# A change to a kernel

A Trainium2 kernel in raw Bass. Each change is traced through the code before it is run; then its result is given, and at the end why.

## The inputs

The reference program's inputs, by name, type and shape:

~~~text
L0_attn_hidden_states: float32 [4, 256, 512]
L0_attn_q_codes: int32 [512, 4096]
L0_attn_q_scales: float32 [4, 4096]
L0_attn_k_codes: int32 [512, 1024]
L0_attn_k_scales: float32 [4, 1024]
L0_attn_v_codes: int32 [512, 1024]
L0_attn_v_scales: float32 [4, 1024]
L0_attn_o_codes: int32 [4096, 512]
L0_attn_o_scales: float32 [32, 512]
L0_ffn_W_gate: float16 [1792, 512]
L0_ffn_W_up: float16 [1792, 512]
L0_ffn_W_down: float16 [512, 1792]
~~~

## The kernel

This version passes the check below. Parts that the changes do not touch are left out, as marked.

~~~python
from contextlib import ExitStack
import concourse.bass as bass
from concourse import mybir
F32 = mybir.dt.float32
F32R = mybir.dt.float32r
F16 = mybir.dt.float16
I32 = mybir.dt.int32
ALU = mybir.AluOpType
ACT = mybir.ActivationFunctionType
P = 128
BATCH, SEQ, HID = 4, 256, 512
TOK = BATCH * SEQ
TT = TOK // P
KT = HID // P
NH, NKV = 32, 8
HPG = NH // NKV
FFN = 1792
MT = FFN // P
MH = MT // 2
# ... lines 20 to 25 stand in the diff
EPS = 1e-5
OFFSET = -8.0
# ... lines 28 to 34 stand in the diff
        def sem(name):
            return whole.enter_context(nc.semaphore(name))
        def sb(name, shape, dt, ctx=whole):
# ... lines 38 to 53 stand in the diff
        ident = sb("ident", [P, P], F32)
        bn = sb("bn", [P, TT, 6], F32)
        mv = sb("mv", [P, TT, 2], F32)
# ... lines 57 to 62 left out
        d_id, d_const = sem("d_id"), sem("d_const")
# ... lines 64 to 66 left out
        d_kw, d_qw, d_oc, d_os = sem("d_kw"), sem("d_qw"), sem("d_oc"), sem("d_os")
        d_gu, d_wd = sem("d_gu"), sem("d_wd")
        d_out = sem("d_out")
        ln_bn, ln_mv, ln_var, ln_sqrt, ln_chain = sem("ln_bn"), sem("ln_mv"), sem("ln_var"), sem("ln_sqrt"), sem("ln_chain")
        ln_xn, ln_t, ln_hi, ln_lo = sem("ln_xn"), sem("ln_t"), sem("ln_hi"), sem("ln_lo")
        vw_prod, vw_hi, vw_lo = sem("vw_prod"), sem("vw_hi"), sem("vw_lo")
# ... lines 73 to 78 stand in the diff
        t_mm, t_hi, t_lo = sem("t_mm"), sem("t_hi"), sem("t_lo")
        pv_mm, pv_hi, pv_lo = sem("pv_mm"), sem("pv_hi"), sem("pv_lo")
        o_mm, o_add = sem("o_mm"), sem("o_add")
        f_wcast, f_gu, f_sg, f_h, f_hi, f_lo, f_dcast, f_dn, f_add = (
            sem(n) for n in ("f_wcast", "f_gu", "f_sg", "f_h", "f_hi", "f_lo", "f_dcast", "f_dn", "f_add"))
# ... lines 84 to 87 left out
        def after_step(g, s):
            return STEPS * g + (s + 1)
        def after_unit(g, half, w):
            return 2 * UNITS * g + (UNITS * half + w + 1)
        def after_weight(g, w):
# ... lines 93 to 106 stand in the diff
                body(g, False, False)
            body(NKV - 1, False, True)
        def earlier(g):
            return not (isinstance(g, int) and g == 0)
        q_codes = sb("q_codes", [P, HPG, KT, P], I32)
        q_scale = sb("q_scale", [P, HPG, KT, P], F32)
        o_codes = sb("o_codes", [P, HPG, HID], I32)
        o_scale = sb("o_scale", [P, HPG, HID], F32)
        gate_16 = [b.bitcast(F16)[:, 0:MH * KT * P].rearrange("p (m k c) -> p m k c", m=MH, k=KT)
                   for b in (q_codes[:].rearrange("p h k d -> p (h k d)"), q_scale[:].rearrange("p h k d -> p (h k d)"))]
        up_16 = [b.bitcast(F16)[:, 0:MH * KT * P].rearrange("p (m k c) -> p m k c", m=MH, k=KT)
# ... lines 118 to 125 stand in the diff
        def stats_dve(dve, n, part):
            def aggregate(t):
                dve.wait_ge(ln_bn, TT * n + t + 1)
# ... lines 129 to 165 left out
        def xn_lo_dve(dve, n, part, banks):
            for t in tiles(part):
                dve.wait_ge(ln_hi, TT * n + t + 1)
                hi, lo = xn_hi[:, :, t * P:(t + 1) * P], xn_lo[:, :, t * P:(t + 1) * P]
                dve.tensor_tensor(lo, banks[t % len(banks)][:].rearrange("p (k c) -> p k c", k=KT), f(hi),
                                  ALU.subtract).then_inc(ln_lo, 1)
        def xn_hi_act(act, n, part, banks):
            for t in tiles(part):
                act.wait_ge(ln_t, TT * n + t + 1)
                act.activation(xn_hi[:, :, t * P:(t + 1) * P],
                               banks[t % len(banks)][:].rearrange("p (k c) -> p k c", k=KT), ACT.Copy).then_inc(ln_hi, 1)
        def xn_pe(pe, n, part, rows, banks):
            for t in tiles(part):
                pe.wait_ge(ln_xn, TT * n + t + 1)
                if t >= len(banks):
                    pe.wait_ge(ln_lo, TT * n + t - len(banks) + 1)
                for k in range(KT):
                    last = pe.transpose(banks[t % len(banks)][:, k * P:(k + 1) * P],
                                        rows[t % len(rows)][:, k * P:(k + 1) * P], ident[:])
                last.then_inc(ln_t, 1)
# ... lines 186 to 190 left out
        def gate_up(pe, n):
            half = slice(n // MT * HALF, (n // MT + 1) * HALF)
            for a, banks in enumerate((ps_gate, ps_up)):
                pe.wait_ge(f_wcast, 2 * n + a + 1)
                if n % MT == 0:
                    pe.wait_ge(ln_lo, TT + TP * (n // MT + 1))
                if n >= 2:
                    pe.wait_ge(f_h, n - 1)
                for k in range(KT):
                    for part in (xn_hi, xn_lo):
                        mm = pe.matmul(banks[n % 2][:], gu_w[n % 2][:, a, k, :], part[:, k, half],
                                       start=(k == 0 and part is xn_hi), stop=(k == KT - 1 and part is xn_lo))
                mm.then_inc(f_gu, 1)
# ... lines 204 to 212 stand in the diff
        sin_sb = sba("sin_sb", [P, SEQ], F32)
        mask = sba("mask", [P, SEQ], F32)
# ... lines 215 to 223 left out
        at_hi = sba("at_hi", [P, 2, HPG, SEQ], F32R)
        at_lo = sba("at_lo", [P, 2, HPG, SEQ], F32R)
# ... lines 226 to 229 left out
        v_out_hi = [q_hi[:, i, 1, :] for i in range(4)]
        v_out_lo = [q_lo[:, i, 1, :] for i in range(4)]
        prob_rows = [p[:].rearrange("p j c -> p (j c)")[:, 0:HID] for p in prob]
        rows_1 = [prob_rows + [rot[0][:], rot[1][:]],
                  prob_rows + [k_codes[:].bitcast(F32).rearrange("p k d -> p (k d)"), k_scale_row]]
# ... lines 235 to 237 left out
        def w_bufs(w):
            if w == 0:
                return k_codes[:], k_scale[:], wk_hi[:], wk_lo[:]
            return q_codes[:, w - 1], q_scale[:, w - 1], wq_hi[:, w - 1], wq_lo[:, w - 1]
# ... lines 242 to 244 left out
            return q_hi[:, w - 1, half, :], q_lo[:, w - 1, half, :]
        def twice(table):
# ... lines 247 to 253 stand in the diff
            def _(sp):
# ... lines 255 to 267 stand in the diff
                    sp.dma_start(o_scale[:].rearrange("p h n -> p (h n)"),
                                 os_[bass.ds(g, 1)].rearrange("g n -> (g n)").partition_broadcast(P)).then_inc(d_os, 16)
                def load_v(g, b):
                    for dst, src in ((vg_hi, v_hi_d), (vg_lo, v_lo_d)):
                        sp.dma_start(f(dst[:, 2 * b:2 * b + 2, :]),
                                     src[bass.ds(g, 1), 2 * b:2 * b + 2].rearrange("g t p d -> p (g t) d")).then_inc(d_vin[b], 16)
                def load_vw(c):
                    sp.dma_start(vw_codes[c], vc[c]).then_inc(d_vw[c], 16)
                    sp.dma_start(vw_prods[c], vs[c].partition_broadcast(P)).then_inc(d_vw[c], 16)
# ... lines 277 to 282 stand in the diff
                load_vw(0)
                sp.wait_ge(w_lo, UNITS)
                load_vw(1)
                sp.wait_ge(vw_lo, KT)
# ... lines 287 to 299 left out
                for i in range(4):
                    sp.wait_ge(d_vout[i], 32 * 4)
                def body(g, first, last):
# ... lines 303 to 308 stand in the diff
                        sp.wait_ge(pv_mm, after_step(g, 0) - 1)
                        load_v(g, BATCH - 1)
                    if not last:
                        sp.wait_ge(o_lo_p, 2 * g + 2)
                        sp.wait_ge(o_lo_v, 2 * g + 2)
# ... lines 314 to 321 left out
                sp.wait_ge(o_lo_p, 2 * NKV)
                sp.wait_ge(o_lo_v, 2 * NKV)
                for a in range(2):
                    sp.dma_start(up_16[a].rearrange("p m k c -> p (m k c)"), wu[a]).then_inc(d_gu, 16)
            @block.scalar
# ... lines 327 to 339 stand in the diff
                    if earlier(g):
# ... lines 341 to 401 stand in the diff
                                for i in range(2):
                                    p = prob[s % 2][:, j, cols[i]]
# ... lines 404 to 412 stand in the diff
                            act.wait_ge(o_prod, HPG * g + HPG)
                            if not first:
# ... lines 415 to 422 stand in the diff
                def lo_part(out, full, hi):
                    return dve.tensor_tensor(out, full, f(hi), ALU.subtract)
                def product(codes, scale):
                    return dve.scalar_tensor_tensor(out=scale, in0=codes, scalar=OFFSET, in1=scale, op0=ALU.add, op1=ALU.mult)
# ... lines 427 to 451 stand in the diff
                        product(vw_codes[c][:, vw_cols(k)], vw_prods[c][:, vw_cols(k)]).then_inc(vw_prod, 1)
                def v_weights_lo(c):
                    for k in range(KT):
                        dve.wait_ge(vw_hi, KT * c + k + 1)
                        lo_part(vw_lo_sb[c][:, vw_cols(k)], vw_prods[c][:, vw_cols(k)], vw_hi_sb[c][:, vw_cols(k)]).then_inc(vw_lo, 1)
                stats_dve(dve, 0, 0)
# ... lines 458 to 507 stand in the diff
                                    dve.wait_ge(t_mm, after_head(g, s - 2, j))
                                dve.wait_ge(s_mm, after_head(g, s, j))
# ... lines 510 to 520 left out
                        if (not first or s >= 1) and s - 1 < STEPS:
                            for j in range(2):
                                dve.wait_ge(t_hi, after_head(g, s - 1, j))
                                lo_part(pt_lo[:, j, :], ps_t[j][:, 0:TRI], pt_hi[:, j, :]).then_inc(t_lo, 1)
                        if s == 3:
# ... lines 526 to 538 stand in the diff
                                dve.reciprocal(rinv[:, s % 2, 2 * j:2 * j + 2], rsum[:, s % 2, 2 * j:2 * j + 2]).then_inc(s_inv, 1)
                            for j in range(2):
                                dve.wait_ge(s_inv, after_head(g, s, j))
                                for i in range(2):
# ... lines 543 to 607 stand in the diff
            @block.tensor
            def _(pe):
                def three(out, a_hi, a_lo, b_hi, b_lo, first, last):
                    pe.matmul(out, a_hi, b_hi, start=first, stop=False)
                    pe.matmul(out, a_hi, b_lo, start=False, stop=False)
# ... lines 613 to 639 stand in the diff
                        if t == 0:
                            pe.wait_ge(vw_lo, KT * c + k + 1)
                        tok, wc = slice(t * P, (t + 1) * P), vw_cols(k)
# ... lines 643 to 652 stand in the diff
                            pe.wait_ge(o_lo_p, 2 * gw + 2)
# ... lines 654 to 660 stand in the diff
                    b = s // 2
                    half, at = b // 2, (b % 2) * SEQ
                    for j in range(2):
# ... lines 664 to 669 left out
                        for i in range(2):
                            q, kk = slice(at + i * P, at + (i + 1) * P), slice(at, at + (i + 1) * P)
                            mm = three(ps_s[j][:, cols[i]], q_hi[:, h, half, q], q_lo[:, h, half, q],
                                       k_hi[:, half, kk], k_lo[:, half, kk], True, True)
                        mm.then_inc(s_mm, 1)
                def transposes(g, s, first):
                    for j in range(2):
# ... lines 677 to 679 left out
                        for n in range(3):
                            mm = pe.transpose(ps_t[j][:, n * P:(n + 1) * P], prob[s % 2][:, j, n * P:(n + 1) * P], ident[:])
                        mm.then_inc(t_mm, 1)
                def values(g, s, first):
# ... lines 684 to 696 stand in the diff
                def body(g, first, last):
                    for s in range(STEPS + (3 if last else 0)):
                        if s < STEPS:
                            scores(g, s, first)
                        if (not first or s >= 1) and s - 1 < STEPS:
                            if s == 0:
# ... lines 703 to 711 stand in the diff
                                values(g - 1, STEPS - 1, False)
# ... lines 713 to 724 stand in the diff
        wd_32 = sb("wd_32", [P, MT, HID], F32R)
        h_hi = sb("h_hi", [P, MT, HALF], F32R)
# ... lines 727 to 729 left out
        with nc.Block() as block:
            @block.sync
            def _(sp):
# ... lines 733 to 738 left out
            def _(act):
# ... lines 740 to 745 left out
                for n in range(NHALF * MT):
# ... lines 747 to 751 left out
                    act.activation(sg[n % 2][:], ps_gate[n % 2][:], ACT.Silu).then_inc(f_sg, 1)
# ... lines 753 to 759 stand in the diff
                dve.wait_ge(o_add, TT * NKV)
# ... lines 761 to 775 left out
                for n in range(NHALF * MT):
# ... lines 777 to 780 left out
                    hidden(n)
# ... lines 782 to 788 stand in the diff
            @block.gpsimd
            def _(pool):
# ... lines 791 to 798 left out
            def _(pe):
                for n in range(NHALF * MT):
                    hf = n // MT
# ... lines 802 to 808 stand in the diff
                    for t in tiles(hf):
                        if t >= 2:
                            pe.wait_ge(f_add, t - 1)
                        for m in range(MT):
                            if t == TP * hf:
                                pe.wait_ge(f_lo, MT * hf + m + 1)
                            for part in (h_hi, h_lo):
                                mm = pe.matmul(ps_dn[t % 2][:], part[:, m, (t % TP) * P:(t % TP + 1) * P], wd_32[:, m, :],
                                               start=(m == 0 and part is h_hi), stop=(m == MT - 1 and part is h_lo))
                        mm.then_inc(f_dn, 1)
def kernel(**inputs):
# ... lines 820 to 822 left out
    a = {n.removeprefix("L0_attn_").removeprefix("L0_ffn_"): np.asarray(v) for n, v in inputs.items()}
# ... lines 824 to 832 stand in the diff
    o_s = a["o_scales"].reshape(NKV, -1)
# ... lines 834 to 838 left out
    cos = np.concatenate([np.cos(angle)] * 2).astype(np.float32)
    sin = np.concatenate([-np.sin(angle), np.sin(angle)]).astype(np.float32)
# ... lines 841 to 847 stand in the diff
    arrays = {n: np.ascontiguousarray(v) for n, v in arrays.items()}
# ... lines 849 to 854 left out
~~~

## The check

Each version is built for the chip and then run in the instruction-level simulator with its race detector on. The run must end, and the outputs must be finite and agree with the reference within bounds. A version can fail by a data race, a semaphore race, a deadlock, NaN or inf, wrong values, a read of memory that it has not written, or a refusal by the build. The simulator fills memory that was never written with NaN and refuses most reads of bytes that still belong to an earlier tile.

## Change 1, to the kernel above

~~~diff
--- before.py
+++ after.py
@@ -20,6 +20,7 @@
 HALF = 512
 NHALF = TOK // HALF
 STEPS = 2 * BATCH
+EX = 2
 UNITS = 1 + HPG
 TRI = P + SEQ
 SCALE = P ** -0.5
@@ -28,7 +29,7 @@
 MASKED = -3.0e38
 def f(ap):
     return ap.bitcast(F32)
-def layer_kernel(nc, x, qc, qs, kc, ks, vc, vs, oc, os_, wg, wu, wd, rope_cos, rope_sin, causal, eye, out):
+def layer_kernel(nc, x, qc, qs, kc, ks, es, vc, vs, oc, os_, wg, wu, wd, rope_cos, rope_sin, causal, eye, out):
     v_hi_d = nc.dram_tensor("v_hi_scratch", (NKV, TT, P, P), F32, kind="Internal").ap()
     v_lo_d = nc.dram_tensor("v_lo_scratch", (NKV, TT, P, P), F32, kind="Internal").ap()
     with ExitStack() as whole:
@@ -38,16 +39,15 @@
             return ctx.enter_context(nc.sbuf_tensor(name, shape, dt))
         def bank(name):
             return whole.enter_context(nc.psum_tensor(name, [P, HALF], F32))
-        ps_unit = [bank(f"ps_unit{i}") for i in range(2)]
+        ps_unit = [bank(f"ps_unit{i}") for i in range(1 + EX)]
         ps_s = [bank(f"ps_s{i}") for i in range(2)]
         ps_t = [bank(f"ps_t{i}") for i in range(2)]
-        ps_pv = bank("ps_pv")
-        ps_o = bank("ps_o")
+        ps_po = bank("ps_po")
         acc = sb("acc", [P, TT, HID], F32)
         xn_hi = sb("xn_hi", [P, KT, TOK], F32R)
         xn_lo = sb("xn_lo", [P, KT, TOK], F32R)
         rot = [sb(f"rot{i}", [P, HALF], F32) for i in range(2)]
-        rot_a = sb("rot_a", [P, HALF], F32)
+        tot = [sb(f"tot{i}", [P, HALF], F32) for i in range(2)]
         k_codes = sb("k_codes", [P, KT, P], I32)
         k_scale = sb("k_scale", [P, KT, P], F32)
         wq_hi = sb("wq_hi", [P, HPG, KT, P], F32R)
@@ -73,6 +73,8 @@
         v_mm, v_hi, v_lo = sem("v_mm"), sem("v_hi"), sem("v_lo")
         w_prod, w_hi, w_lo = sem("w_prod"), sem("w_hi"), sem("w_lo")
         o_prod, o_hi, o_lo_p, o_lo_v = sem("o_prod"), sem("o_hi"), sem("o_lo_p"), sem("o_lo_v")
+        d_es, e_copy = sem("d_es"), sem("e_copy")
+        u_base, u_acc = sem("u_base"), sem("u_acc")
         u_mm, u_swap, u_cos, u_sin, u_rot, u_hi, u_lo = (sem(n) for n in ("u_mm", "u_swap", "u_cos", "u_sin", "u_rot", "u_hi", "u_lo"))
         s_mm, s_max, s_neg, s_exp, s_inv, s_nrm = (sem(n) for n in ("s_mm", "s_max", "s_neg", "s_exp", "s_inv", "s_nrm"))
         s_seen = sem("s_seen")
@@ -93,14 +95,19 @@
             return UNITS * g + (w + 1)
         def after_out(g, b, i):
             return TT * g + (2 * b + i + 1)
-        def units_of(s, last):
-            if s >= STEPS:
-                return []
-            if s < 4:
-                return ([(0, 1, 0)] if s == 0 else []) + [(0, 1, 1 + s)]
-            return [] if last else ([(1, 0, 0)] if s == 4 else []) + [(1, 0, 1 + s - 4)]
+        def issued(s, first, last):
+            if s < 0:
+                return [] if first else {-1: [(0, 1, 0)], -2: [(0, 0, 3), (0, 0, 4)]}[s]
+            if s < 3:
+                return {0: [(0, 1, 1)], 1: [(0, 1, 2)], 2: [(0, 1, 3), (0, 1, 4)]}[s]
+            return [] if last or s >= STEPS else {3: [(1, 0, 0)], 4: [(1, 0, 1)], 5: [(1, 0, 2)], 6: [(1, 0, 3), (1, 0, 4)],
+                                                  7: [(1, 1, 0)]}[s]
+        def late(s, first, last):
+            return issued(s - 1, first, last)[-1:]
+        def mid(s, first, last):
+            return issued(s, first, last)[:-1] if s >= 0 else []
         def weights_of(s, last):
-            return [] if last else {1: [0], 3: [1], 4: [2], 5: [3], 6: [4]}.get(s, [])
+            return [] if last else {1: [0], 2: [1], 3: [2], 4: [3], 5: [4]}.get(s, [])
         def groups(eng, body):
             body(0, True, False)
             with eng.Fori(1, NKV - 1) as g:
@@ -118,8 +125,9 @@
                  for b in (o_codes[:].rearrange("p h n -> p (h n)"), o_scale[:].rearrange("p h n -> p (h n)"))]
         gu_w = [wq_hi[:, 2 * i:2 * i + 2] for i in range(2)]
         k_scale_row = k_scale[:].rearrange("p k d -> p (k d)")
-        rows_2 = [rot[0][:], rot[1][:], rot_a[:], k_scale_row]
-        four_banks = ps_t + [ps_pv, ps_o]
+        rows_2 = [rot[0][:], rot[1][:], tot[0][:], tot[1][:]]
+        banks_1 = ps_t + ps_s
+        banks_2 = [ps_unit, ps_t + [ps_po, ps_unit[2]]]
         TP = TT // 2
         def tiles(part):
             return range(TP * part, TP * part + TP)
@@ -204,9 +212,11 @@
         attn_scope = whole.enter_context(ExitStack())
         def sba(name, shape, dt):
             return sb(name, shape, dt, attn_scope)
-        wq_lo = sba("wq_lo", [P, HPG, KT, P], F32R)
+        wq_lo = sba("wq_lo", [P, HPG, KT - EX, P], F32R)
         wk_hi = sba("wk_hi", [P, KT, P], F32R)
-        wk_lo = sba("wk_lo", [P, KT, P], F32R)
+        wk_lo = sba("wk_lo", [P, KT - EX, P], F32R)
+        e_next = sba("e_next", [P, UNITS, EX], F32)
+        e_scale = sba("e_scale", [P, UNITS, EX], F32)
         wo_hi = sba("wo_hi", [P, HPG, HID], F32R)
         wo_lo = sba("wo_lo", [P, HPG, HID], F32R)
         cos_sb = sba("cos_sb", [P, SEQ], F32)
@@ -247,7 +257,7 @@
             return table[:].rearrange("p (a s) -> p a s", a=1).broadcast_to([P, 2, SEQ])
         def two(ap):
             return ap.rearrange("p (a s) -> p a s", a=2)
-        def unit_slot(half, w):
+        def slot(half, w):
             return (UNITS * half + w) % 2
         with nc.Block() as block:
             @block.sync
@@ -255,13 +265,16 @@
                 def load_x(part):
                     for t in tiles(part):
                         sp.dma_start(acc[:, t, :], x[t]).then_inc(d_x[t], 16)
+                def load_e(g):
+                    sp.dma_start(e_next[:].rearrange("p w k -> p (w k)"),
+                                 es[bass.ds(g, 1)].rearrange("g p n -> (g p) n")).then_inc(d_es, 16)
                 def load_kq(g):
                     sp.dma_start(k_codes[:], kc[bass.ds(g, 1)].rearrange("g p k d -> (g p) k d")).then_inc(d_kw, 16)
-                    sp.dma_start(k_scale[:].rearrange("p k d -> p (k d)"),
+                    sp.dma_start(k_scale[:, EX:].rearrange("p k d -> p (k d)"),
                                  ks[bass.ds(g, 1)].rearrange("g n -> (g n)").partition_broadcast(P)).then_inc(d_kw, 16)
                     sp.dma_start(q_codes[:], qc[bass.ds(g, 1)].rearrange("g p h k d -> (g p) h k d")).then_inc(d_qw, 16)
-                    sp.dma_start(q_scale[:].rearrange("p h k d -> p (h k d)"),
-                                 qs[bass.ds(g, 1)].rearrange("g n -> (g n)").partition_broadcast(P)).then_inc(d_qw, 16)
+                    sp.dma_start(q_scale[:, :, EX:].rearrange("p h k d -> p h (k d)"),
+                                 qs[bass.ds(g, 1)].rearrange("g h n -> (g h) n").partition_broadcast(P)).then_inc(d_qw, 16)
                 def load_oc(g):
                     sp.dma_start(o_codes[:], oc[bass.ds(g, 1)].rearrange("g p h n -> (g p) h n")).then_inc(d_oc, 16)
                 def load_os(g):
@@ -277,6 +290,7 @@
                 load_x(0)
                 sp.dma_start(ident[:], eye).then_inc(d_id, 16)
                 load_kq(0)
+                load_e(0)
                 load_x(1)
                 for dst, src in ((cos_sb, rope_cos), (sin_sb, rope_sin), (mask, causal)):
                     sp.dma_start(dst[:], src).then_inc(d_const, 16)
@@ -303,6 +317,8 @@
                     if not last:
                         sp.wait_ge(w_lo, after_weight(g, UNITS - 1))
                         load_kq(g + 1)
+                        sp.wait_ge(e_copy, g + 1)
+                        load_e(g + 1)
                         sp.wait_ge(o_prod, HPG * g + HPG)
                         load_oc(g + 1)
                     if not first:
@@ -327,13 +343,18 @@
             def _(act):
                 def copy(out, in_):
                     return act.activation(out, in_, ACT.Copy)
+                def unit_base(g, half, w):
+                    act.wait_ge(u_mm, EX * after_unit(g, half, w) - EX + 1)
+                    if earlier(g) or half or w >= 2:
+                        act.wait_ge(u_rot, after_unit(g, half, w) - 2)
+                    copy(tot[slot(half, w)][:], ps_unit[0][:]).then_inc(u_base, 1)
                 def unit_swap(g, half, w):
-                    n = unit_slot(half, w)
-                    act.wait_ge(u_mm, after_unit(g, half, w))
+                    n = slot(half, w)
+                    act.wait_ge(u_acc, EX * after_unit(g, half, w))
                     if earlier(g) or half or w >= 2:
                         act.wait_ge(u_lo, after_unit(g, half, w) - 2)
-                    copy(rot[n][0:64, :], ps_unit[n][64:128, :]).then_inc(u_swap, 1)
-                    copy(rot[n][64:128, :], ps_unit[n][0:64, :]).then_inc(u_swap, 1)
+                    copy(rot[n][0:64, :], tot[n][64:128, :]).then_inc(u_swap, 1)
+                    copy(rot[n][64:128, :], tot[n][0:64, :]).then_inc(u_swap, 1)
                 def unit_hi(g, half, w):
                     hi, _ = u_bufs(half, w)
                     act.wait_ge(u_rot, after_unit(g, half, w))
@@ -341,61 +362,69 @@
                         act.wait_ge(s_mm, after_head(g - 1, 4 * half + 3, 1))
                     elif half and w:
                         act.wait_ge(d_vout[w - 1], 32 * 4)
-                    copy(hi, rot[unit_slot(half, w)][:]).then_inc(u_hi, 1)
+                    copy(hi, rot[slot(half, w)][:]).then_inc(u_hi, 1)
                 def weight_hi(g, w):
-                    _, prod, hi, _ = w_bufs(w)
+                    codes, prod, hi, _ = w_bufs(w)
+                    act.wait_ge(d_kw if w == 0 else d_qw, 32 * (g + 1))
+                    if earlier(g):
+                        act.wait_ge(u_mm, EX * after_unit(g - 1, 1, w))
+                    act.activation(hi[:, 0:EX], codes[:, 0:EX], ACT.Copy, bias=OFFSET).then_inc(w_hi, 1)
                     act.wait_ge(w_prod, after_weight(g, w))
-                    if earlier(g):
-                        act.wait_ge(u_mm, after_unit(g - 1, 1, w))
-                    copy(hi, prod).then_inc(w_hi, 1)
+                    copy(hi[:, EX:], prod[:, EX:]).then_inc(w_hi, 1)
                 def v_weights_hi(c):
                     for k in range(KT):
                         act.wait_ge(vw_prod, KT * c + k + 1)
                         copy(vw_hi_sb[c][:, vw_cols(k)], vw_prods[c][:, vw_cols(k)]).then_inc(vw_hi, 1)
                 sqrt_act(act, 0, 0)
-                xn_hi_act(act, 0, 0, four_banks)
+                xn_hi_act(act, 0, 0, banks_1)
                 for w in range(3):
                     weight_hi(0, w)
+                unit_base(0, 0, 0)
                 unit_swap(0, 0, 0)
                 weight_hi(0, 3)
                 sqrt_act(act, 0, 1)
+                unit_base(0, 0, 1)
                 unit_swap(0, 0, 1)
+                weight_hi(0, 4)
+                xn_hi_act(act, 0, 1, banks_1)
                 unit_hi(0, 0, 0)
-                weight_hi(0, 4)
-                xn_hi_act(act, 0, 1, four_banks)
+                unit_base(0, 0, 2)
+                unit_swap(0, 0, 2)
                 unit_hi(0, 0, 1)
-                unit_swap(0, 0, 2)
                 v_weights_hi(0)
-                unit_hi(0, 0, 2)
-                unit_swap(0, 0, 3)
-                unit_hi(0, 0, 3)
-                unit_swap(0, 0, 4)
-                unit_hi(0, 0, 4)
                 for n in range(2 * TT):
-                    if n == 3:
-                        v_weights_hi(1)
                     act.wait_ge(v_mm, n + 1)
                     if n >= 4:
                         act.wait_ge(d_vout[n % 4], 32 * (n // 4))
                     copy(v_out_hi[n % 4], ps_s[n % 2][:]).then_inc(v_hi, 1)
+                    if n < 3:
+                        unit_base(0, (n + 3) // UNITS, (n + 3) % UNITS)
+                        unit_swap(0, (n + 3) // UNITS, (n + 3) % UNITS)
+                        unit_hi(0, 0, n + 2)
+                    if n == 3:
+                        unit_hi(0, 1, 0)
+                        v_weights_hi(1)
                 def body(g, first, last):
-                    pending = [] if first else [(0, 0, UNITS - 1)]
                     for s in range(STEPS + (3 if last else 0)):
                         if (not first or s >= 2) and s - 2 < STEPS:
                             act.wait_ge(pv_mm, after_step(g, s - 2))
                             if not first or s >= 6:
                                 act.wait_ge(o_mm, after_out(g, (s - 2) // 2 - 2, 1))
-                            copy(at_hi[:, ((s - 2) // 2) % 2, 2 * (s % 2):2 * (s % 2) + 2, :], two(ps_pv[:])).then_inc(pv_hi, 1)
+                            copy(at_hi[:, ((s - 2) // 2) % 2, 2 * (s % 2):2 * (s % 2) + 2, :], two(ps_po[:])).then_inc(pv_hi, 1)
+                        for dg, half, w in late(s - 1, first, last) + mid(s - 1, first, last):
+                            unit_hi(g + dg, half, w)
                         if last and s == STEPS:
                             sqrt_act(act, 1, 0)
                         if last and s == STEPS + 1:
-                            xn_hi_act(act, 1, 0, ps_unit)
+                            xn_hi_act(act, 1, 0, banks_2[0])
                         if (not first or s >= 1) and s - 1 < STEPS:
                             for j in range(2):
                                 act.wait_ge(t_mm, after_head(g, s - 1, j))
                                 if not first or s >= 2:
                                     act.wait_ge(pv_mm, after_step(g, s - 2))
                                 copy(pt_hi[:, j, :], ps_t[j][:, 0:TRI]).then_inc(t_hi, 1)
+                        for dg, half, w in late(s, first, last):
+                            unit_swap(g + dg, half, w)
                         if s < STEPS:
                             for j in range(2):
                                 act.wait_ge(s_neg, after_head(g, s, j))
@@ -404,9 +433,8 @@
                                     c = 2 * j + i
                                     act.activation(p, p, ACT.Exp, bias=nmax[:, s % 2, c:c + 1], scale=SCALE,
                                                    accum_out=rsum[:, s % 2, c:c + 1]).then_inc(s_exp, 1)
-                        for dg, half, w in pending:
-                            unit_hi(g + dg, half, w)
-                        pending = units_of(s, last)
+                        for dg, half, w in mid(s, first, last):
+                            unit_base(g + dg, half, w)
                         for w in weights_of(s, last):
                             weight_hi(g + 1, w)
                         if s == 2:
@@ -415,8 +443,10 @@
                                 act.wait_ge(o_mm, after_out(g - 1, BATCH - 1, 1))
                             for h in range(HPG):
                                 copy(wo_hi[:, h, :], o_scale[:, h, :]).then_inc(o_hi, 1)
-                        for dg, half, w in pending:
+                        for dg, half, w in mid(s, first, last):
                             unit_swap(g + dg, half, w)
+                        for dg, half, w in issued(s, first, last)[-1:]:
+                            unit_base(g + dg, half, w)
                 groups(act, body)
             @block.vector
             def _(dve):
@@ -427,25 +457,33 @@
                 def weight_prod(g, w):
                     codes, scale, _, _ = w_bufs(w)
                     dve.wait_ge(d_kw if w == 0 else d_qw, 32 * (g + 1))
-                    product(codes, scale).then_inc(w_prod, 1)
+                    product(codes[:, EX:], scale[:, EX:]).then_inc(w_prod, 1)
                 def out_prod(g, h):
                     dve.wait_ge(d_oc, 16 * (g + 1))
                     dve.wait_ge(d_os, 16 * (g + 1))
                     product(o_codes[:, h, :], o_scale[:, h, :]).then_inc(o_prod, 1)
-                def unit_cos(g, half, w):
-                    n = unit_slot(half, w)
-                    dve.wait_ge(u_swap, 2 * after_unit(g, half, w))
-                    if earlier(g) or half or w:
-                        dve.wait_ge(u_rot, after_unit(g, half, w) - 1)
-                    dve.tensor_tensor(two(rot_a[:]), two(ps_unit[n][:]), twice(cos_sb), ALU.mult).then_inc(u_cos, 1)
+                def next_scales(g):
+                    dve.wait_ge(d_es, 16 * (g + 1))
+                    if earlier(g):
+                        dve.wait_ge(u_acc, EX * after_unit(g - 1, 1, UNITS - 1))
+                    dve.tensor_copy(e_scale[:], e_next[:]).then_inc(e_copy, 1)
+                def unit_gather(g, half, w):
+                    n, done = slot(half, w), EX * (after_unit(g, half, w) - 1)
+                    if half == 0 and w == 0:
+                        dve.wait_ge(e_copy, g + 1)
+                    dve.wait_ge(u_base, after_unit(g, half, w))
+                    for k in range(EX):
+                        dve.wait_ge(u_mm, done + k + 1)
+                        if k:
+                            dve.wait_ge(u_acc, done + k)
+                        dve.scalar_tensor_tensor(out=tot[n][:], in0=ps_unit[1 + k][:], scalar=e_scale[:, w, k:k + 1],
+                                                 in1=tot[n][:],
+                                                 op0=ALU.mult, op1=ALU.add).then_inc(u_acc, 1)
                 def unit_add(g, half, w):
-                    n = unit_slot(half, w)
+                    n = slot(half, w)
                     dve.wait_ge(u_cos, after_unit(g, half, w))
                     dve.wait_ge(u_sin, after_unit(g, half, w))
-                    dve.tensor_tensor(rot[n][:], rot_a[:], rot[n][:], ALU.add).then_inc(u_rot, 1)
-                def unit_rotate(g, half, w):
-                    unit_cos(g, half, w)
-                    unit_add(g, half, w)
+                    dve.tensor_tensor(rot[n][:], tot[n][:], rot[n][:], ALU.add).then_inc(u_rot, 1)
                 def v_weights(c):
                     dve.wait_ge(d_vw[c], 32)
                     for k in range(KT):
@@ -458,50 +496,53 @@
                 rstd_dve(dve, 0, 0)
                 normalise_tiles(dve, 0, 0, rows_1[0])
                 weight_prod(0, 0)
-                xn_lo_dve(dve, 0, 0, four_banks)
+                xn_lo_dve(dve, 0, 0, banks_1)
                 for w in (1, 2, 3):
                     weight_prod(0, w)
+                next_scales(0)
                 stats_dve(dve, 0, 1)
-                dve.wait_ge(d_const, 3 * 16)
-                unit_cos(0, 0, 0)
+                unit_gather(0, 0, 0)
                 rstd_dve(dve, 0, 1)
                 dve.wait_ge(w_lo, 1)
                 normalise_tiles(dve, 0, 1, rows_1[1])
+                unit_gather(0, 0, 1)
+                weight_prod(0, 4)
+                xn_lo_dve(dve, 0, 1, banks_1)
                 unit_add(0, 0, 0)
-                unit_cos(0, 0, 1)
-                weight_prod(0, 4)
+                unit_gather(0, 0, 2)
+                v_weights(0)
                 unit_add(0, 0, 1)
-                xn_lo_dve(dve, 0, 1, four_banks)
-                unit_cos(0, 0, 2)
-                v_weights(0)
-                unit_add(0, 0, 2)
                 v_weights_lo(0)
-                unit_rotate(0, 0, 3)
-                unit_rotate(0, 0, 4)
                 for n in range(2 * TT):
+                    dve.wait_ge(v_hi, n + 1)
+                    lo_part(v_out_lo[n % 4], ps_s[n % 2][:], v_out_hi[n % 4]).then_inc(v_lo, 1)
+                    if n < 3:
+                        unit_gather(0, (n + 3) // UNITS, (n + 3) % UNITS)
+                        unit_add(0, 0, n + 2)
                     if n == 3:
+                        unit_add(0, 1, 0)
                         v_weights(1)
                         v_weights_lo(1)
-                    dve.wait_ge(v_hi, n + 1)
-                    lo_part(v_out_lo[n % 4], ps_s[n % 2][:], v_out_hi[n % 4]).then_inc(v_lo, 1)
                 for h in range(HPG):
                     out_prod(0, h)
-                def add_out(g, b, i):
-                    dve.wait_ge(o_mm, after_out(g, b, i))
-                    tile = acc[:, (2 * b + i) % TT, :]
-                    dve.tensor_tensor(tile, tile, ps_o[:], ALU.add).then_inc(o_add, 1)
+                def add_out(g, s):
+                    dve.wait_ge(o_mm, TT * g + (s - 2))
+                    tile = acc[:, (s - 3) % TT, :]
+                    dve.tensor_tensor(tile, tile, ps_po[:], ALU.add).then_inc(o_add, 1)
                 def body(g, first, last):
-                    pending = [] if first else [(0, 0, UNITS - 1)]
                     for s in range(STEPS + (3 if last else 0)):
-                        out_now = s % 2 == 0 and (not first or s >= 4)
-                        if out_now:
-                            add_out(g, s // 2 - 2, 0)
                         if (not first or s >= 2) and s - 2 < STEPS:
                             dve.wait_ge(pv_hi, after_step(g, s - 2))
                             at = ((s - 2) // 2) % 2, slice(2 * (s % 2), 2 * (s % 2) + 2)
-                            lo_part(at_lo[:, at[0], at[1], :], two(ps_pv[:]), at_hi[:, at[0], at[1], :]).then_inc(pv_lo, 1)
+                            lo_part(at_lo[:, at[0], at[1], :], two(ps_po[:]), at_hi[:, at[0], at[1], :]).then_inc(pv_lo, 1)
+                        for dg, half, w in mid(s - 1, first, last):
+                            unit_add(g + dg, half, w)
+                        if s == 4 and not last:
+                            next_scales(g + 1)
+                        for dg, half, w in late(s, first, last):
+                            unit_gather(g + dg, half, w)
                         if last and s == STEPS + 1:
-                            xn_lo_dve(dve, 1, 0, ps_unit)
+                            xn_lo_dve(dve, 1, 0, banks_2[0])
                         if s < STEPS:
                             for j in range(2):
                                 if not first or s >= 2:
@@ -526,13 +567,17 @@
                             for h in (2, 3):
                                 dve.wait_ge(o_hi, HPG * g + h + 1)
                                 lo_part(wo_lo[:, h, :], o_scale[:, h, :], wo_hi[:, h, :]).then_inc(o_lo_v, 1)
-                        for dg, half, w in pending:
-                            unit_rotate(g + dg, half, w)
+                        for dg, half, w in mid(s, first, last):
+                            unit_gather(g + dg, half, w)
+                        if not first or s >= 3:
+                            add_out(g, s)
                         for w in weights_of(s, last):
                             weight_prod(g + 1, w)
                         if s in (6, 7) and not last:
                             for h in (2 * (s - 6), 2 * (s - 6) + 1):
                                 out_prod(g + 1, h)
+                        for dg, half, w in late(s, first, last):
+                            unit_add(g + dg, half, w)
                         if s < STEPS:
                             for j in range(2):
                                 dve.wait_ge(s_exp, after_tile(g, s, j, 1))
@@ -543,65 +588,58 @@
                                     p = prob[s % 2][:, j, cols[i]]
                                     c = 2 * j + i
                                     dve.tensor_scalar(p, p, rinv[:, s % 2, c:c + 1], None, ALU.mult).then_inc(s_nrm, 1)
-                        if out_now:
-                            add_out(g, s // 2 - 2, 1)
-                        if last and s == STEPS - 2:
+                        if last and s == STEPS - 1:
                             dve.wait_ge(o_add, after_out(g, 1, 1))
                             stats_dve(dve, 1, 0)
                         if last and s == STEPS:
                             rstd_dve(dve, 1, 0)
                             dve.wait_ge(u_lo, after_unit(g, 1, UNITS - 1))
                             normalise_tiles(dve, 1, 0, rows_2)
-                        units = units_of(s, last)
-                        for dg, half, w in units[:-1]:
-                            unit_rotate(g + dg, half, w)
-                        pending = units[-1:]
                 groups(dve, body)
             @block.gpsimd
             def _(pool):
                 def lo_part(out, full, hi):
                     return pool.tensor_tensor(out, full, f(hi), ALU.subtract)
-                def unit_sin(g, half, w):
-                    n = unit_slot(half, w)
+                def unit_cos_sin(g, half, w):
+                    n = slot(half, w)
                     pool.wait_ge(u_swap, 2 * after_unit(g, half, w))
+                    pool.tensor_tensor(two(tot[n][:]), two(tot[n][:]), twice(cos_sb), ALU.mult).then_inc(u_cos, 1)
                     pool.tensor_tensor(two(rot[n][:]), two(rot[n][:]), twice(sin_sb), ALU.mult).then_inc(u_sin, 1)
                 def unit_lo(g, half, w):
                     hi, lo = u_bufs(half, w)
                     pool.wait_ge(u_hi, after_unit(g, half, w))
-                    lo_part(lo, rot[unit_slot(half, w)][:], hi).then_inc(u_lo, 1)
+                    lo_part(lo, rot[slot(half, w)][:], hi).then_inc(u_lo, 1)
                 def weight_lo(g, w):
                     _, prod, hi, lo = w_bufs(w)
-                    pool.wait_ge(w_hi, after_weight(g, w))
-                    lo_part(lo, prod, hi).then_inc(w_lo, 1)
+                    pool.wait_ge(w_hi, 2 * after_weight(g, w))
+                    lo_part(lo, prod[:, EX:], hi[:, EX:]).then_inc(w_lo, 1)
                 for w in range(3):
                     weight_lo(0, w)
                 pool.wait_ge(d_const, 3 * 16)
-                unit_sin(0, 0, 0)
+                unit_cos_sin(0, 0, 0)
                 weight_lo(0, 3)
-                unit_sin(0, 0, 1)
-                unit_lo(0, 0, 0)
                 weight_lo(0, 4)
-                unit_lo(0, 0, 1)
-                for w in (2, 3, 4):
-                    unit_sin(0, 0, w)
-                    unit_lo(0, 0, w)
+                for n in range(1, UNITS + 1):
+                    unit_cos_sin(0, n // UNITS, n % UNITS)
+                    unit_lo(0, 0, n - 1)
+                unit_lo(0, 1, 0)
                 def body(g, first, last):
-                    pending = [] if first else [(0, 0, UNITS - 1)]
                     for s in range(STEPS):
-                        for dg, half, w in pending:
+                        for dg, half, w in late(s - 1, first, last) + mid(s - 1, first, last):
                             unit_lo(g + dg, half, w)
-                        pending = units_of(s, last)
+                        for dg, half, w in late(s, first, last):
+                            unit_cos_sin(g + dg, half, w)
                         for w in weights_of(s, last):
                             weight_lo(g + 1, w)
                         if s == 2:
                             for h in (0, 1):
                                 pool.wait_ge(o_hi, HPG * g + h + 1)
                                 lo_part(wo_lo[:, h, :], o_scale[:, h, :], wo_hi[:, h, :]).then_inc(o_lo_p, 1)
-                        for dg, half, w in pending:
-                            unit_sin(g + dg, half, w)
+                        for dg, half, w in mid(s, first, last):
+                            unit_cos_sin(g + dg, half, w)
                     if last:
                         pool.wait_ge(d_gu, 4 * 16)
-                        pool.wait_ge(u_mm, after_unit(g, 1, UNITS - 1))
+                        pool.wait_ge(u_mm, EX * after_unit(g, 1, UNITS - 1))
                         for n in range(2):
                             gate_up_cast(pool, n)
                 groups(pool, body)
@@ -613,27 +651,35 @@
                     return pe.matmul(out, a_lo, b_hi, start=False, stop=last)
                 def project(g, half, w):
                     _, _, hi, lo = w_bufs(w)
-                    n = unit_slot(half, w)
+                    done = EX * (after_unit(g, half, w) - 1)
+                    tokens = slice(half * HALF, (half + 1) * HALF)
                     pe.wait_ge(w_lo, after_weight(g, w))
-                    if earlier(g) or half or w >= 2:
-                        pe.wait_ge(u_cos, after_unit(g, half, w) - 2)
-                    for k in range(KT):
-                        tokens = slice(half * HALF, (half + 1) * HALF)
-                        mm = three(ps_unit[n][:], hi[:, k, :], lo[:, k, :], xn_hi[:, k, tokens], xn_lo[:, k, tokens],
-                                   k == 0, k == KT - 1)
+                    def by_codes(k):
+                        pe.matmul(ps_unit[1 + k][:], hi[:, k, :], xn_hi[:, k, tokens], start=True, stop=False)
+                        return pe.matmul(ps_unit[1 + k][:], hi[:, k, :], xn_lo[:, k, tokens], start=False, stop=True)
+                    if earlier(g) or half or w:
+                        pe.wait_ge(u_acc, done - EX + 1)
+                    by_codes(0)
+                    if earlier(g) or half or w:
+                        pe.wait_ge(u_base, after_unit(g, half, w) - 1)
+                    for k in range(EX, KT):
+                        mm = three(ps_unit[0][:], hi[:, k, :], lo[:, k - EX, :], xn_hi[:, k, tokens], xn_lo[:, k, tokens],
+                                   k == EX, k == KT - 1)
                     mm.then_inc(u_mm, 1)
+                    for k in range(1, EX):
+                        if earlier(g) or half or w:
+                            pe.wait_ge(u_acc, done - EX + k + 1)
+                        by_codes(k).then_inc(u_mm, 1)
                 pe.wait_ge(d_id, 16)
-                xn_pe(pe, 0, 0, rows_1[0], four_banks)
+                xn_pe(pe, 0, 0, rows_1[0], banks_1)
                 pe.wait_ge(ln_lo, TP)
-                for w in range(3):
-                    project(0, 0, w)
-                xn_pe(pe, 0, 1, rows_1[1], four_banks)
-                for w in (3, 4):
-                    project(0, 0, w)
+                project(0, 0, 0)
+                project(0, 0, 1)
+                xn_pe(pe, 0, 1, rows_1[1], banks_1)
+                project(0, 0, 2)
+                pe.wait_ge(ln_lo, TT)
                 for n in range(2 * TT):
                     c, t = n // TT, n % TT
-                    if c == 0:
-                        pe.wait_ge(ln_lo, t + 1)
                     if n >= 2:
                         pe.wait_ge(v_lo, n - 1)
                     for k in range(KT):
@@ -643,10 +689,11 @@
                         mm = three(ps_s[n % 2][:], xn_hi[:, k, tok], xn_lo[:, k, tok],
                                    vw_hi_sb[c][:, wc], vw_lo_sb[c][:, wc], k == 0, k == KT - 1)
                     mm.then_inc(v_mm, 1)
-                def output(g, b, i):
-                    pe.wait_ge(pv_lo, after_step(g, 2 * b + 1))
-                    if not (isinstance(g, int) and g == 0 and b == 0 and i == 0):
-                        pe.wait_ge(o_add, after_out(g, b, i) - 1)
+                    if n < 3:
+                        project(0, (n + 3) // UNITS, (n + 3) % UNITS)
+                def output(g, s):
+                    b, i = (s - 3) // 2, (s - 3) % 2
+                    pe.wait_ge(pv_lo, after_step(g, s - 2))
                     gw = g if b >= 0 else g - 1
                     for h in range(HPG):
                         if h == 0:
@@ -654,7 +701,7 @@
                         if h == 2:
                             pe.wait_ge(o_lo_v, 2 * gw + 2)
                         q = slice(i * P, (i + 1) * P)
-                        mm = three(ps_o[:], at_hi[:, b % 2, h, q], at_lo[:, b % 2, h, q], wo_hi[:, h, :], wo_lo[:, h, :],
+                        mm = three(ps_po[:], at_hi[:, b % 2, h, q], at_lo[:, b % 2, h, q], wo_hi[:, h, :], wo_lo[:, h, :],
                                    h == 0, h == HPG - 1)
                     mm.then_inc(o_mm, 1)
                 def scores(g, s, first):
@@ -684,13 +731,15 @@
                     b = s // 2
                     pe.wait_ge(d_vin[b], 32 * (g + 1))
                     pe.wait_ge(t_lo, after_head(g, s, 1))
-                    if not first or s >= 1:
+                    if not first or s >= 2:
+                        pe.wait_ge(o_add, TT * g + (s - 1))
+                    elif s >= 1:
                         pe.wait_ge(pv_lo, after_step(g, s - 1))
                     for n in range(2):
-                        out = ps_pv[:] if n == 0 else two(ps_pv[:])[:, :, P:SEQ]
+                        out = ps_po[:] if n == 0 else two(ps_po[:])[:, :, P:SEQ]
                         kcols = slice(0, SEQ) if n == 0 else slice(SEQ, TRI)
                         if n == 0:
-                            out = two(ps_pv[:])
+                            out = two(ps_po[:])
                         mm = three(out, vg_hi[:, 2 * b + n, :], vg_lo[:, 2 * b + n, :],
                                    pt_hi[:, :, kcols], pt_lo[:, :, kcols], n == 0, n == 1)
                     mm.then_inc(pv_mm, 1)
@@ -703,9 +752,15 @@
                                 transposes(g - 1, STEPS - 1, False)
                             else:
                                 transposes(g, s - 1, first)
-                        if s % 2 == 0 and (not first or s >= 4):
-                            output(g, s // 2 - 2, 1)
-                        for dg, half, w in units_of(s, last):
+                        for dg, half, w in mid(s, first, last):
+                            project(g + dg, half, w)
+                        if last and s == STEPS + 1:
+                            gate_up(pe, 0)
+                        if last and s == STEPS + 2:
+                            gate_up(pe, 1)
+                        if not first or s >= 3:
+                            output(g, s)
+                        for dg, half, w in issued(s, first, last)[-1:]:
                             project(g + dg, half, w)
                         if (not first or s >= 1) and s - 1 < STEPS:
                             if s == 0:
@@ -713,12 +768,7 @@
                             else:
                                 values(g, s - 1, first)
                         if last and s == STEPS:
-                            xn_pe(pe, 1, 0, rows_2, ps_unit)
-                            gate_up(pe, 0)
-                        if s % 2 == 1 and (not first or s >= 3) and s - 3 < STEPS:
-                            output(g, (s - 3) // 2, 0)
-                        if last and s == STEPS + 1:
-                            gate_up(pe, 1)
+                            xn_pe(pe, 1, 0, rows_2, banks_2[0])
                 groups(pe, body)
         attn_scope.close()
         wd_16 = sb("wd_16", [P, MT, HID], F16)
@@ -753,7 +803,7 @@
                     if n >= 1 and n != MT:
                         hidden_hi(n - 1)
                     if n == 1:
-                        xn_hi_act(act, 1, 1, four_banks)
+                        xn_hi_act(act, 1, 1, banks_2[1])
                 hidden_hi(NHALF * MT - 1)
             @block.vector
             def _(dve):
@@ -782,7 +832,7 @@
                     if n >= 1 and n != MT:
                         hidden_lo(n - 1)
                     if n == 1:
-                        xn_lo_dve(dve, 1, 1, four_banks)
+                        xn_lo_dve(dve, 1, 1, banks_2[1])
                 hidden_lo(NHALF * MT - 1)
                 for t in range(TP, TT):
                     down_add(t)
@@ -802,7 +852,7 @@
                     if n >= 2:
                         gate_up(pe, n)
                     if n == 1:
-                        xn_pe(pe, 1, 1, rows_2, four_banks)
+                        xn_pe(pe, 1, 1, rows_2, banks_2[1])
                     if n % MT < MT - 1:
                         continue
                     pe.wait_ge(f_dcast, MT)
@@ -824,9 +874,11 @@
     def halves(w):
         return w.reshape(w.shape[0], -1, P // 2, 2).swapaxes(2, 3).reshape(w.shape)
     q_c = halves(a["q_codes"]).reshape(KT, P, NKV, HPG, P).transpose(2, 1, 3, 0, 4)
-    q_s = halves(a["q_scales"]).reshape(KT, NKV, HPG, P).transpose(1, 2, 0, 3).reshape(NKV, -1)
+    q_s = halves(a["q_scales"]).reshape(KT, NKV, HPG, P).transpose(1, 2, 0, 3)
     k_c = halves(a["k_codes"]).reshape(KT, P, NKV, P).transpose(2, 1, 0, 3)
-    k_s = halves(a["k_scales"]).reshape(KT, NKV, P).transpose(1, 0, 2).reshape(NKV, -1)
+    k_s = halves(a["k_scales"]).reshape(KT, NKV, P).transpose(1, 0, 2)
+    e_s = np.concatenate([k_s[:, None], q_s], 1)[:, :, 0:EX].transpose(0, 3, 1, 2).reshape(NKV, P, -1)
+    q_s, k_s = q_s[:, :, EX:].reshape(NKV, HPG, -1), k_s[:, EX:].reshape(NKV, -1)
     v_c = a["v_codes"].reshape(KT, P, 2, HALF).transpose(2, 1, 0, 3).reshape(2, P, -1)
     v_s = a["v_scales"].reshape(KT, 2, HALF).transpose(1, 0, 2).reshape(2, -1)
     o_c = a["o_codes"].reshape(NKV, HPG, P, HID).transpose(0, 2, 1, 3)
@@ -841,7 +893,7 @@
     mask = np.zeros((P, SEQ), np.float32)
     mask[:, P:] = np.where(np.arange(P)[None, :] <= np.arange(P)[:, None], 0.0, MASKED)
     arrays = {
-        "x": a["hidden_states"].reshape(TT, P, HID), "qc": q_c, "qs": q_s, "kc": k_c, "ks": k_s, "vc": v_c, "vs": v_s,
+        "x": a["hidden_states"].reshape(TT, P, HID), "qc": q_c, "qs": q_s, "kc": k_c, "ks": k_s, "es": e_s, "vc": v_c, "vs": v_s,
         "oc": o_c, "os": o_s, "wg": ffn(a["W_gate"]), "wu": ffn(a["W_up"]), "wd": w_d,
         "rope_cos": cos, "rope_sin": sin, "causal": mask, "eye": np.eye(P, dtype=np.float32),
     }
~~~

### Trace

1. Diff, in order.
- `EX = 2`; new input `es`.
- PSUM: `ps_unit` grows to 3 banks; `ps_pv` and `ps_o` merge into `ps_po`.
- SBUF: `rot_a` is replaced by `tot[2]`; `wq_lo`/`wk_lo` lose EX blocks; `e_next`, `e_scale` are new.
- Semaphores: `d_es`, `e_copy`, `u_base`, `u_acc` are new; `u_mm` now counts 2 per unit and `w_hi` 2 per weight.
- Schedule: `units_of` becomes `issued`/`late`/`mid`; `weights_of` moves; `banks_1`, `banks_2`, `rows_2` change.
- SP: `load_e`, partial scale loads. ACT: `unit_base`, `weight_hi` with a bias, new order. DVE: `unit_gather`, `next_scales`, `add_out(g, s)`. Pool: cos and sin. PE: `by_codes`, `output(g, s)`, a new wait in `values`.
- Host: `es`, trimmed scales.

2. Space. PSUM is 3+2+2+1 = 8 banks, which fits. Per partition, SBUF gains 2 KiB (`tot` for `rot_a`) and 80 bytes, and loses 4 KiB (`wq_lo`) and 1 KiB (`wk_lo`). While `attn_scope` is open, it shrinks.

3. Host layout. Concatenation gives [8,5,4,128]; `[:, :, 0:EX]` then transpose gives [8,128,5,2]. Partition = output column, so `e_scale[:, w, k:k+1]` is the row scale of block k. The position of `es` matches the signature order. `hi[:, 0:EX]` holds code-8, a small integer, so no lo part is needed. Values agree.

4. One unit. `by_codes(0)` has no increment, but the ps_unit[0] group that follows it increments `u_mm`. The Trainium skill's TensorE page says matmuls complete in program order, so `u_mm >= done + 1` covers both banks. `by_codes(1)` brings `done + 2`. Does the next unit overwrite a bank early? For unit 2, done = 2: waits are `u_acc >= 1` (bank 1), `u_base >= 1` (bank 0), `u_acc >= 2` (bank 2). Each names the reader of its bank.

5. `tot` and `rot`. `unit_base` waits `u_rot` of unit n-2, the last reader of that slot. Pool's cos multiplies `tot` in place after `u_swap` reaches 2n, so both half copies have read. `unit_swap` waits `u_lo` n-2 before writing `rot`. Closed. DVE lost `dve.wait_ge(d_const, 3 * 16)`: is its mask read ordered? `unit_add(0, 0, 0)` waits `u_cos`, which Pool raises only after its own `d_const` wait. Ordered.

6. Scales. `load_e(g + 1)` waits `e_copy >= g + 1`; `next_scales(g + 1)` at s = 4 waits `u_acc >= 2 * after_unit(g, 1, 4)`. Unit (0,1,4) is gathered as `late(3)`, one step before. Unit (1,0,0) is gathered at s = 4 after the copy. Closed.

7. Weights. `weight_hi(g + 1, w)` waits `u_mm` of unit (g,1,w). Issue steps for w = 0..4 are: previous step 7, then 0, 1, 2, 2. Weight steps are 1 to 5. All are later. `weight_lo` waits `w_hi >= 2 * after_weight`, covering both copies, and `load_kq` waits `w_lo`, so ACT's direct read of the codes is also finished.

8. Preamble. PE projects units 0 and 1, transposes part 1, projects unit 2, then waits `ln_lo >= 8` before `ps_s` is reused. ACT reaches `unit_base` for unit 1 after swap 0; DVE reaches gather 1 after normalising, which needs `sqrt_act(act, 0, 1)`, placed before that base. Units 3, 4 and (1,0) pair across n = 0, 1, 2 on PE, ACT and DVE, and their adds, hi and lo parts follow. No cycle shows.

9. Shared `ps_po`, a middle trip. At step S, `output(g, S)` waits `pv_lo >= 8g + S - 1`, i.e. the values of step S-2 evacuated; `add_out` waits `o_mm >= 8g + S - 2`; `values(g, S - 1)` waits `o_add >= 8g + S - 2`. The two uses alternate. At S = 0 of group g, output waits `pv_lo >= 8g - 1` and `values(g - 1, 7)` waits `o_add >= 8(g - 1) + 6 = 8g - 2`. Consistent. First group: values step 1 waits `pv_lo >= 1`, and output starts at S = 3. Closed there.

10. Shared `ps_po`, the last trips. In the last body g = 7 and `range(STEPS + 3)` gives S = 0..10. The guard `if not first or s >= 3:` has no upper bound, so `output(7, S)` runs at S = 8, 9, 10. Its wait is `pe.wait_ge(pv_lo, after_step(g, s - 2))` with `STEPS * g + (s + 1)`. S = 8 asks 56 + 7 = 63; S = 9 asks 64; S = 10 asks after_step(7, 8) = 65.

11. Can `pv_lo` reach 65? Its increment on DVE stands under `(not first or s >= 2) and s - 2 < STEPS`. The first body runs S = 2..7, 6 increments. The six middle bodies give 8 each, 48. The last body gives S = 0..9, 10. The total is 64. PE's `values` likewise covers 8 steps for 8 groups. No printed line adds a 65th, and the name is used only for the attention value parts. The old `output` asked `after_step(g, 2 * b + 1)`, which for b = 3 is 64 for both halves; the new expression drops that bound.

12. Consequence. PE stops at S = 10 before the matmuls of (b = 3, i = 1). `o_mm` stays at 63, DVE's `add_out(7, 10)` asks 56 + 8 = 64 and blocks, and the block never ends.

13. Anything sooner? `wo_hi` is rewritten at s = 2 after `o_mm >= 8g`, which is `output(g, 2)`, with its own `pv_lo >= 8g + 1` met. Bank reuse by `xn_pe(pe, 1, 0, rows_2, banks_2[0])` follows DVE's normalise, which comes after `u_lo` of the last unit. The definitions of `ps_gate` and `ps_up` are left out, so they decide nothing here. New operands: Pool touches only SBUF, and `unit_gather` takes one PSUM tensor, both legal.

14. Weighing. Everything traced before the last step of the last group is ordered. The wait for 65 against 64 increments holds on every schedule, so a hang is forecast; the builder's acceptance of the Copy with a bias is a small remaining doubt.

Verdict before the run: it deadlocks (chance of passing: 3 in 100).

### Result

The version deadlocked.

~~~text
DeadlockException: Deadlock detected!
simulate(): machine quiescent with 6 timeline(s) still parked — deadlock:
  The program has branches, so an instruction said to be still to come may never run.
  Core 0: PE is stuck at I-5188 (EventSemaphore, just before kernel.py:649): pv_lo (Sem172) is 64 and must be >= 65. Everything found on this core that adds to it has run; DVE I-2758 (TensorTensor, kernel.py:454) is the last in program order.
  Core 0: ACT is stuck at I-5208 (EventSemaphore, just before kernel.py:151): barrier_Pool_Activation_PE_DVE_SP_release (Sem97) is 0 and must be >= 1. PL I-5217 (EventSemaphore, just before kernel.py:197) would add 4, but comes 1 instruction after I-5216, where PL is stuck; 1 more instruction would add to it.
  Core 0: SP is stuck at I-5214 (EventSemaphore, just before kernel.py:783): barrier_Pool_Activation_PE_DVE_SP_release (Sem97) is 0 and must be >= 1. PL I-5217 (EventSemaphore, just before kernel.py:197) would add 4, but comes 1 instruction after I-5216, where PL is stuck; 1 more instruction would add to it.
  Core 0: PL is stuck at I-5216 (EventSemaphore, just before kernel.py:197): barrier_Pool_Activation_PE_DVE_SP_gather (Sem96) is 2 and must be >= 4. SP I-6530 (Drain, just after kernel.py:786) would add 1, but comes 12 instructions after I-5214, where SP is stuck; 5 more instructions would add to it.
  Core 0: DVE is stuck at I-2770 (TensorTensor, kernel.py:531): o_mm (Sem173) is 63 and must be >= 64. PE I-5201 (Matmult, kernel.py:651) would add 1, but comes 12 instructions after I-5188, where PE is stuck.
~~~

## Trying a fix

Steps 10 to 12 found this fault: PE stands at pv_lo 64 against 65, DVE at o_mm 63 against 64. The repair must cap the request at 64 and, since no values call precedes the last output, wait for o_add 63 before overwriting ps_po.

~~~diff
--- before.py
+++ after.py
@@ -694,5 +694,7 @@
                 def output(g, s):
                     b, i = (s - 3) // 2, (s - 3) % 2
-                    pe.wait_ge(pv_lo, after_step(g, s - 2))
+                    pe.wait_ge(pv_lo, after_step(g, min(s - 2, STEPS - 1)))
+                    if s == STEPS + 2:
+                        pe.wait_ge(o_add, TT * g + (s - 3))
                     gw = g if b >= 0 else g - 1
                     for h in range(HPG):
~~~

The cap changes only s = 10, where 64 is reachable. The new wait asks o_add >= 56 + 7 = 63, which add_out(7, 9) supplies after output(7, 9) has raised o_mm to 63, so no cycle forms and ps_po is read before it is overwritten. The remaining risk is the feed-forward block, not yet reached, with its changed banks and left-out definitions of ps_gate and ps_up. That risk looks small. Chance of passing: 90 in 100.

The patched version passed the check.

The passing run confirms that both waits can be met and that the feed-forward block ends too; it was not run on a chip. The patch cures the fault and gives up no part of the change. "no values call precedes the last output" is too broad: `values(7, 7)` is issued at s = 8, but none stands between the last two outputs. Neither wait was tested alone. The `o_add` wait could also stand in `body`, before `output(g, s)`.

## Why change 1 failed

The rule comes from the code: a `wait_ge` passes only if enough increments exist, and a bank may be rewritten only after its last reader. Before the change, `after_step(g, 2 * b + 1)` kept the first count within reach, and the wait on `o_add` at `after_out(g, b, i) - 1` guarded `ps_o`, the bank that `output` then wrote.

A chip would hang too: the Trainium skill's page on debugging hangs lists unsatisfiable semaphore waits as a cause of hangs.

The trace in hindsight. The forecast was right, and steps 10 to 12 decided it. Step 9 gives the chain that guards `ps_po`: `values` waits on `o_add`, and `output` waits on `pv_lo`. The trace did not add that this chain has no link between `output(7, 9)` and `output(7, 10)`, which the patched version supplies. The doubt in step 14 about the Copy with a bias is settled for the build and the simulator, since the patched version passed. Step 13 rightly left `ps_gate` and `ps_up` undecided.

To carry over. When a wait's target is rewritten from a bounded tile index to a running step index, evaluate it at the last trip of the drain steps against the total of increments. Check there too that the reuse of a shared bank still waits for its last reader.
